# A change to a kernel

A Trainium2 kernel in raw Bass. Each change is traced through the code before it is run; then its result is given, and at the end why.

## The inputs

The reference program's inputs, by name, type and shape:

~~~text
L0_attn_a_x: float32 [8, 512, 256]
L0_attn_a_Wq: float32 [256, 1024]
L0_attn_a_Wk: float32 [256, 2048]
L0_attn_a_Wv: float32 [256, 2048]
L0_attn_a_Wb: float32 [256, 16]
L0_attn_a_Wa: float32 [256, 8]
L0_attn_a_A_log: float32 [8]
L0_attn_a_dt_bias: float32 [8]
L0_attn_a_conv_q_w: float32 [1024, 1, 4]
L0_attn_a_conv_k_w: float32 [2048, 1, 4]
L0_attn_a_conv_v_w: float32 [2048, 1, 4]
L0_attn_a_Wg: float32 [256, 1024]
L0_attn_a_norm_w: float32 [128]
L0_attn_a_Wo: float32 [1024, 256]
L0_attn_b_Wq: float32 [256, 2048]
L0_attn_b_Wk: float32 [256, 512]
L0_attn_b_Wv: float32 [256, 512]
L0_attn_b_Wg: float32 [2048, 4]
L0_attn_b_Wd: float32 [512, 4]
L0_attn_b_Wo: float32 [2048, 256]
L0_ffn_W1: float32 [512, 256]
L0_ffn_b1: float32 [512]
L0_ffn_W2: float32 [512, 512]
L0_ffn_b2: float32 [512]
L0_ffn_W3: float32 [256, 512]
L0_ffn_b3: float32 [256]
~~~

## The kernel

This version passes the check below. Parts that the changes do not touch are left out, as marked.

~~~python
from contextlib import ExitStack
import numpy as np
import concourse.bass as bass
from concourse import mybir
ACT = mybir.ActivationFunctionType
ALU = mybir.AluOpType
F32 = mybir.dt.float32
F32R = mybir.dt.float32r
AX_X = mybir.AxisListType.X
P = 128
B, L, D = 8, 512, 256
KD = D // P
TT = L // P
H = 8
NJ = 2
C = 64
# ... lines 17 to 19 left out
LN_EPS = 1e-5
# ... lines 21 to 23 left out
HKV, G = 4, 4
UNREACHED = 1.0e28
NLEV = 7
CONSTS = {}
# ... lines 28 to 34 left out
def constants():
    m = np.zeros((P, NCONST), np.float32)
    def put(name, a):
        lo, hi = CONSTS[name]
# ... lines 39 to 51 left out
    for l in range(NLEV):
        s = 1 << l
        for n in range(C):
            pair = n // s
# ... lines 56 to 66 left out
        self.eng, self.sem, self.n, self.base = eng, sem, 0, 0
# ... lines 68 to 75 left out
    def turn(self, base, n=0):
        self.base, self.n = base, n
def build_tables(nc, io, sems):
    BH = B * H
    with ExitStack() as ctx:
        def sb(name, shape, dtype=F32):
            return ctx.enter_context(nc.sbuf_tensor(name, shape, dtype))
        def ps(name, shape):
            return ctx.enter_context(nc.psum_tensor(name, shape, F32))
# ... lines 85 to 87 left out
        heads = sb("t_heads", [C, 2 * H])
        x = sb("t_x", [P, TT, D])
        xn = sb("t_xn", [P, TT, D])
# ... lines 91 to 93 left out
        eps = sb("t_eps", [P, 1])
# ... lines 95 to 109 left out
        wh_hi, wh_lo = (sb(f"t_wh_{n}", [P, KD * NB, P], F32R) for n in ("hi", "lo"))
# ... lines 111 to 116 left out
        def columns(first):
            return ab[:].rearrange("p b (c n) -> p b n c", n=NAB)[:, :, first:first + H, :]
        block = ctx.enter_context(nc.Block())
        @block.sync
        def _(sp):
            sp.dma_start(const[:], io["consts"]).then_inc(s["t_const"], 16)
            sp.dma_start(w_ab[:], io["w_ab"].rearrange("(k p) n -> p k n", p=P)).then_inc(s["t_const"], 16)
            sp.dma_start(heads[:], io["head_ab"].partition_broadcast(C)).then_inc(s["t_const"], 16)
            def load_head(h):
                sp.dma_start(wh[:], io["w_heads"][bass.ds(h, 1)].rearrange("a p k n c -> p (a k n) c")).then_inc(s["t_wh"], 16)
            def store_head(h):
                sp.wait_ge(s["t_split"], 2 * h + 2)
                for i, piece in enumerate((wh_hi, wh_lo)):
                    sp.dma_start(io["ws_d"][bass.ds(h, 1), i:i + 1].rearrange("a i p n c -> p (a i n) c"),
                                 piece[:].bitcast(F32)).then_inc(s["t_ws"], 16)
            load_head(0)
            with sp.Fori(0, B) as b:
                sp.wait_ge(s["t_xn"], b + 1)
                sp.dma_start(x[:], io["x"][bass.ds(b, 1)].rearrange("a (m p) d -> p (a m) d", p=P)).then_inc(s["t_x"], 16)
                store_head(b)
                load_head(b + 1)
                sp.wait_ge(s["t_xT"], b + 1)
                sp.dma_start(io["xT_d"][bass.ds(b, 1)].rearrange("a p k l -> p (a k) l"), xT[:]).then_inc(s["t_out"], 16)
            store_head(H)
            sp.wait_ge(s["t_ws"], 32 * (H + 1) + 1)
            sp.wait_ge(s["t_tab"], 1)
            sp.dma_start(io["tab_d"].rearrange("b h p k -> p (b h) k"), tab[:].rearrange("p h k c -> p h (k c)")).then_inc(s["t_out"], 16)
            sp.wait_ge(s["t_out"], 16 * B + 16 + 1)
        @block.gpsimd
        def _(pool):
            nc.gpsimd.memset(eps[:], LN_EPS).then_inc(s["t_init"], 1)
            nc.gpsimd.memset(tab[:], 0.0).then_inc(s["t_init"], 1)
            for i, name in enumerate(("t_xn", "t_out", "t_tr", "t_sig", "t_ws")):
                nc.gpsimd.memset(start[:, i:i + 1], 0.0).then_inc(s[name], 1)
            def split_head(h):
                pool.wait_ge(s["t_wh"], 16 * h + 16)
                pool.wait_ge(s["t_ws"], 32 * h + 1)
                nc.gpsimd.tensor_tensor(wh_hi[:], wh[:], cc["ones"].unsqueeze(1).to_broadcast([P, KD * NB, P]), ALU.mult).then_inc(s["t_split"], 1)
                pool.wait_ge(s["t_split"], 2 * h + 1)
                nc.gpsimd.tensor_tensor(wh_lo[:], wh[:], wh_hi[:], ALU.subtract).then_inc(s["t_split"], 1)
            pool.wait_ge(s["t_const"], 48)
            with pool.Fori(0, H + 1) as h:
                split_head(h)
        @block.tensor
        def _(pe):
# ... lines 162 to 185 left out
        def _(act):
            act.wait_ge(s["t_init"], 2)
            act.wait_ge(s["t_const"], 48)
            nc.scalar.activation(heads[:, H:2 * H], heads[:, H:2 * H], ACT.Exp).then_inc(s["t_A"], 1)
            with act.Fori(0, B) as b:
                act.wait_ge(s["t_mv"], b + 1)
                nc.scalar.activation(rstd[:], mv[:, :, 1], ACT.Sqrt, bias=eps[:]).then_inc(s["t_std"], 1)
                act.wait_ge(s["t_tr"], b + 2)
                act.wait_ge(s["t_out"], 16 * b + 1)
                nc.scalar.activation(xT[:], ps_x[:], ACT.Copy).then_inc(s["t_xT"], 1)
                act.wait_ge(s["t_ab"], b + 1)
                nc.scalar.activation(ab[:, bass.ds(b, 1), :], ps_ab[0:C, 0:NC * NAB].unsqueeze(1), ACT.Copy).then_inc(s["t_sig"], 1)
            act.wait_ge(s["t_sig"], B + 1)
            for j in range(NJ):
                nc.scalar.activation(by_batch(beta[:, j]), columns(j * H), ACT.Sigmoid).then_inc(s["t_beta"], 1)
            act.wait_ge(s["t_abs"], 1)
            nc.scalar.activation(a_exp[:], a_abs[:], ACT.Exp, scale=-1.0).then_inc(s["t_exp"], 1)
            act.wait_ge(s["t_sum"], 1)
            v = [ps_tab[:, i, 0:BH * NC].rearrange("p (h c) -> p h c", c=NC) for i in range(4)]
            nc.scalar.activation(tab[:, :, 1, :], v[0], ACT.Exp).then_inc(s["t_dec"], 1)
            nc.scalar.activation(tab[:, :, 3, :], v[1], ACT.Exp).then_inc(s["t_dec"], 1)
            nc.scalar.activation(tab[:, :, 2, :], v[2], ACT.Exp).then_inc(s["t_dec"], 1)
            nc.scalar.activation(tab[:, :, 0, :], v[3], ACT.Copy).then_inc(s["t_dec"], 1)
        @block.vector
        def _(dve):
# ... lines 211 to 260 left out
NB = 6
def delta_rule(nc, io, sems):
    with ExitStack() as ctx:
        def sb(name, shape, dtype=F32):
            return ctx.enter_context(nc.sbuf_tensor(name, shape, dtype))
        def ps(name, shape):
            return ctx.enter_context(nc.psum_tensor(name, shape, F32))
        def two(name, shape, dtype=F32):
# ... lines 269 to 275 left out
        x_hi, x_lo = (sb(f"g_x_{i}", [P, KD, L], F32R) for i in ("hi", "lo"))
        w_hi, w_lo = (two(f"g_w_{i}", [P, KD, NB, P], F32R) for i in ("hi", "lo"))
# ... lines 278 to 296 left out
        U = two("g_U", [P, NC, P])
# ... lines 298 to 317 left out
        on = sb("g_on", [P, TT, P])
        oT = sb("g_oT", [P, L])
# ... lines 320 to 343 left out
        block = ctx.enter_context(nc.Block())
        @block.sync
        def _(sp):
# ... lines 347 to 351 left out
            def weights(h, par):
# ... lines 353 to 355 left out
                sp.dma_start(taps[par][:], io["taps"][bass.ds(h, 1)].rearrange("a p n t -> p (a n) t")).then_inc(s[f"d_w{par}"], 16)
            def turn(u, par, b, h):
                sp.wait_ge(s["d_tabfree"], u + 1)
                sp.dma_start(tab[par][:].rearrange("p k c -> p (k c)"), io["tab_d"][bass.ds(b, 1), bass.ds(h, 1)]
                             .rearrange("a h p k -> p (a h k)")).then_inc(s[f"d_tab{par}"], 16)
                sp.dma_start(g_low[par][C:P, :], io["tab_d"][bass.ds(b, 1), bass.ds(h, 1), 0:C, 4 * NC:5 * NC]
                             .rearrange("a h p k -> p (a h k)")).then_inc(s[f"d_tab{par}"], 16)
                sp.wait_ge(s["d_proj"], NB * u + 1)
                sp.wait_ge(s["d_conv"], 5 * u + 1)
                weights(h + 1, 1 - par)
                store(u)
            weights(0, 0)
            sp.wait_ge(s["d_zero2"], 1)
            with sp.Fori(0, B) as b:
                sp.wait_ge(s["d_xsplit"], 2 * b + 1)
                sp.dma_start(xT[:], io["xT_d"][bass.ds(b, 1)].rearrange("a p k l -> p (a k) l")).then_inc(s["d_xT"], 16)
# ... lines 372 to 379 left out
        def _(pe):
# ... lines 381 to 390 left out
            def transposes(bank, src, n, sem):
                dst = by_chunk(bank)
                for c in range(n):
                    mm = M.transpose(dst[:, c, :], src(c), ident)
                mm.then_inc(sem, 1)
# ... lines 396 to 415 left out
            def lev_un(u, l, hf):
                pe.wait_ge(s["d_nus"], NL2 * u + 2 * l + hf + 1)
                for c in range(HC):
                    rows = C if l == NLEV - 1 and c else P
                    mm = M.matmul(lev[hf][0:rows, c, 0:C], T[0:rows, hf * HC + c, 0:rows], nu[0:rows, hf * HC + c, :], start=True, stop=True)
                mm.then_inc(s["d_un"], 1)
            def lev_T(u, o, l, hf):
                pe.wait_ge(s["d_U"], NL2 * u + 1 + 2 * l + hf + 1)
                for c in range(HC):
                    rows = C if l == NLEV - 2 and c else P
# ... lines 426 to 437 left out
            def chain_s(u, par, c, made):
# ... lines 439 to 446 left out
                dst = ob[(c % 2) * C:(c % 2 + 1) * C, c // 2, :]
# ... lines 448 to 457 left out
            def turn(u, par, pair, b, own=True, inverse=True):
                o = 1 - par
                made = u + 1 if inverse else u
                rows = lambda x: x[:].rearrange("p (c t) j -> p c (t j)", c=NC)
                if own:
                    pe.wait_ge(s["d_xsplit"], 2 * b + 3)
                    pe.wait_ge(s[f"d_w{par}"], 48 * pair + 48)
# ... lines 465 to 552 left out
                if own:
                    pe.wait_ge(s["d_qsq"], u + 1)
                    pe.wait_ge(s["d_knT"], 2 * u + 2)
                    dst = by_chunk(kq_b, C)
# ... lines 557 to 559 left out
                    for hf in (0, 1):
                        dst = by_chunk(gram_b[hf])
# ... lines 562 to 575 left out
        def _(act):
            A = nc.scalar.activation
            def silu(u, n):
                act.wait_ge(s["d_conv"], 5 * u + 1 + n + 1)
                dst = {K0: kT[:, :, 0], K1: kT[:, :, 1], V0: vT[:, :, 0], V1: vT[:, :, 1], QB: qT[:]}[n]
                if n == QB:
                    act.wait_ge(s["d_qg"], u + 1)
                A(dst, conv[n % 2][:], ACT.Silu).then_inc(s["d_silu"], 1)
# ... lines 584 to 598 left out
            def turn(u, par, pair=None, own=True, inverse=True):
                if own:
                    act.wait_ge(s[f"d_w{par}"], 48 * pair + 48)
# ... lines 602 to 670 left out
        def _(dve):
# ... lines 672 to 675 left out
            def convolve(u, par, n, first, last):
                y, x = conv[n % 2], BANK[n]
                for k in range(first, last):
# ... lines 679 to 681 left out
                    else:
                        dve.wait_ge(ch.sem, ch.base + conv_link[0])
# ... lines 684 to 695 left out
            def lev_add(u, o, l, hf):
                dst = blk(half(U[o], hf), l, 1)
                if l == 0:
# ... lines 699 to 701 left out
                    V.tensor_tensor(dst, dst, packed(half(nu, hf), l), ALU.add).then_inc(s["d_U"], 1)
                else:
                    dve.wait_ge(s["d_un"], NT2 * u + 2 * (l - 1) + hf + 1)
                    rows = C if l == NLEV - 1 else P
                    V.tensor_tensor(dst[0:rows], dst[0:rows], packed(lev[hf][:, :, 0:C], l)[0:rows], ALU.add).then_inc(s["d_U"], 1)
            def chain_R(u, par, c):
                dve.wait_ge(s["d_ks"], (NC - 1) * u + c)
                V.scalar_tensor_tensor(out=R[:], in0=chn[:, 0, :], scalar=ctab[par][:, 0, c:c + 1], in1=bv[par][:, c, :],
                                       op0=ALU.mult, op1=ALU.add).then_inc(s["d_R"], 1)
# ... lines 711 to 718 left out
            def finish_a(u, par):
                dve.wait_ge(s["d_osq"], u + 1)
                ch.link(V.tensor_reduce(oss[:], osq[:], AX_X, ALU.add))
                V.scalar_tensor_tensor(out=oden[:], in0=oss[:], scalar=1.0 / P, in1=qden[par][:], op0=ALU.mult, op1=ALU.add).then_inc(s["d_oden"], 1)
            def finish_b(u):
                dve.wait_ge(s["d_osd"], u + 1)
                ch.link(V.reciprocal(orec[:], osd[:]))
                V.tensor_tensor(on[:], ob[:], orec[:].unsqueeze(2).to_broadcast([P, TT, P]), ALU.mult).then_inc(s["d_on"], 1)
# ... lines 727 to 731 left out
            def turn(u, par, pair=None, own=True, inverse=True, base=None):
                ch.turn(u * PER if base is None else base)
                o = 1 - par
                if own:
                    dve.wait_ge(s[f"d_tab{par}"], 32 * pair + 32)
# ... lines 737 to 740 left out
                    V.tensor_tensor(gsum[:, 0], g, cc["le"].unsqueeze(1).to_broadcast([P, NC, C]), ALU.mult).then_inc(s["d_gm0"], 1)
                    V.tensor_tensor(gsum[:, 1], g, cc["gt"].unsqueeze(1).to_broadcast([P, NC, C]), ALU.mult).then_inc(s["d_gm"], 1)
# ... lines 743 to 747 left out
                if own:
                    dve.wait_ge(s[f"d_w{par}"], 48 * pair + 48)
# ... lines 750 to 779 left out
                for hf in (0, 1):
                    if inverse:
                        lev_mask(u, 5, hf)
                    if own:
                        dve.wait_ge(s["d_vtr"], 2 * u + 1 + hf)
                        V.tensor_tensor(half(bv[par], hf), by_chunk(vtr_b[hf]), tab[par][:, 0, hf * HC:(hf + 1) * HC].unsqueeze(2).to_broadcast([P, HC, P]),
# ... lines 786 to 790 left out
                for hf in (0, 1):
                    if inverse:
                        lev_add(u, o, 5, hf)
                    if own:
                        V.tensor_tensor(half(kn, hf), by_chunk(ktr_b[hf]), rk[:, hf * HC:(hf + 1) * HC].unsqueeze(2).to_broadcast([P, HC, P]),
# ... lines 796 to 801 left out
                if own:
                    dve.wait_ge(s["d_qsq"], u + 1)
                    ch.link(V.tensor_reduce(ssq[:], sqq[:], AX_X, ALU.add))
                    V.tensor_scalar(qden[par][:], ssq[:], NORM_GUARD, P * LN_EPS, ALU.max, ALU.mult)
# ... lines 806 to 809 left out
                if own:
# ... lines 811 to 813 left out
                    for hf in (0, 1):
                        dve.wait_ge(s["d_gram"], 2 * u + 1 + hf)
                        V.tensor_tensor(half(Lm, hf).rearrange("p c (t j) -> p c t j", j=NJ), by_chunk(gram_b[hf]).rearrange("p c (t j) -> p c t j", j=NJ),
                                        half(dm, hf).unsqueeze(3).to_broadcast([P, HC, C, NJ]), ALU.mult).then_inc(s["d_L"], 1)
                if own and PER != ch.n:
                    raise ValueError(f"links of one turn: {ch.n}")
            for t in (oT, knT[0], kend[0], bv[0], U[0], knT[1], kend[1], bv[1]):
# ... lines 821 to 825 left out
            with dve.Fori(0, B) as b:
# ... lines 827 to 831 left out
        @block.gpsimd
        def _(pool):
            G = nc.gpsimd
            def split_x(b):
                pool.wait_ge(s["d_xT"], 16 * b + 16)
                pool.wait_ge(s["d_proj"], b * (NB * H) + 1)
                flat = lambda t: t[:].rearrange("p k (m l) -> p (k m) l", l=P)
                one = cc["ones"].unsqueeze(1).to_broadcast([P, KD * TT, P])
                G.tensor_tensor(flat(x_hi), flat(xT), one, ALU.mult).then_inc(s["d_xsplit"], 1)
                pool.wait_ge(s["d_xsplit"], 2 * b + 2)
                G.tensor_tensor(flat(x_lo), flat(xT), flat(x_hi), ALU.subtract).then_inc(s["d_xsplit"], 1)
            def turn(u, par, pair):
                bc = lambda a: a.unsqueeze(2).to_broadcast([P, NC, C])
                pool.wait_ge(s[f"d_tab{par}"], 32 * pair + 32)
                pool.wait_ge(s["d_exp"], 3 * u + 1)
                G.tensor_tensor(dm[:], dm[:], bc(tab[par][:, 0, :]), ALU.mult).then_inc(s["d_dp"], 1)
                pool.wait_ge(s["d_exp"], 3 * u + 2)
                G.tensor_tensor(dmt[:], dmt[:], cc["reach"].unsqueeze(1).to_broadcast([P, NC, C]), ALU.mult).then_inc(s["d_dp"], 1)
                pool.wait_ge(s["d_o"], u + 1)
                G.tensor_tensor(ctab[par][:], tab[par][:, 1:3, :], cc["ones"][:, 0:2 * NC].rearrange("p (k c) -> p k c", k=2), ALU.mult)
                eye = cc["ident"].unsqueeze(1).to_broadcast([P, NC, P])
                G.tensor_tensor(U[par][:], eye, eye, ALU.mult).then_inc(s["d_init"], 1)
                pool.wait_ge(s["d_silu"], 5 * u + 1 + 5)
                pool.wait_ge(s["d_exp"], 3 * u + 3)
                G.tensor_tensor(qg[par][:], qT[:], gam[:], ALU.mult).then_inc(s["d_qg"], 1)
                pool.wait_ge(s["d_kn"], 2 * u + 2)
                G.tensor_tensor(kend[par][:], kn[:], tab[par][:, 3, :].unsqueeze(2).to_broadcast([P, NC, P]), ALU.mult).then_inc(s["d_kend"], 1)
                pool.wait_ge(s["d_bv"], 2 * u + 2)
                pool.wait_ge(s["d_gm"], u + 1)
                pool.wait_ge(s["d_tabfree"], u + 2)
                G.tensor_tensor(scrap[:, 0:1], scrap[:, 1:2], scrap[:, 1:2], ALU.mult).then_inc(s["d_tabfree"], 1)
# ... lines 863 to 868 left out
            for name, count in START.items():
                for _ in range(count):
# ... lines 871 to 874 left out
            with pool.Fori(0, B) as b:
# ... lines 876 to 884 left out
def feed_forward(nc, io, sems, p, src, dst, delta_out):
    with ExitStack() as ctx:
        def sb(name, shape, dtype=F32):
            return ctx.enter_context(nc.sbuf_tensor(f"{p}_{name}", shape, dtype))
        def ps(name, shape):
            return ctx.enter_context(nc.psum_tensor(f"{p}_{name}", shape, F32))
        def parts(name, shape):
            return tuple(sb(f"{name}_{i}", shape, F32R) for i in ("hi", "lo"))
        s = {n: sems[f"{p}_{n}"] for n in FFN_SEMS}
        ident = sb("ident", [P, P])
        F1, F2 = io["w1T"].shape[1], io["w2T"].shape[1]
        N1, N2 = F1 // P, F2 // P
        raw_a = sb("raw_a", [P, max(N1 * F2, H * D)])
        raw_1, raw_3 = sb("raw_1", [P, KD * F1]), sb("raw_3", [P, N2 * D])
        w1, w2, w3 = parts("w1", [P, KD, F1]), parts("w2", [P, N1, F2]), parts("w3", [P, N2, D])
        b1, b2, b3 = sb("b1", [P, N1]), sb("b2", [P, N2]), sb("b3", [P, D])
        wo = parts("wo", [P, H, D]) if delta_out else None
        oT = sb("oT", [P, H, L]) if delta_out else None
        o_hi, o_lo = parts("o", [P, H, L]) if delta_out else (None, None)
        x = [sb(f"x{i}", [P, TT, D]) for i in (0, 1)]
        xb = [sb(f"xb{i}", [P, TT, D]) for i in (0, 1)]
        xn = sb("xn", [P, TT, D])
        stats, mv, rstd, eps = sb("stats", [P, TT, 6]), sb("mv", [P, TT, 2]), sb("rstd", [P, TT]), sb("eps", [P, 1])
        mark, start = sb("mark", [P, 1]), sb("start", [P, 1])
        x_hi, x_lo = parts("xT", [P, KD, L])
        hs = sb("hs", [P, N1, L])
        h1_hi, h1_lo = parts("h1", [P, N1, L])
        h2_hi, h2_lo = parts("h2", [P, N2, L])
        wide = [ps(f"wide{i}", [P, 2, D]) for i in (0, 1)]
        xps = [ps(f"xps{i}", [P, L]) for i in (0, 1)]
        hid = [ps(f"hid{i}", [P, L]) for i in range(4)]
        rows = lambda ap: ap.rearrange("a (m p) d -> p (a m) d", p=P)
        flat = lambda t: t[:].rearrange("p k n -> p (k n)")
        assert N1 == N2 == 4
        weights = ([(wo, raw_a, "wo_in")] if delta_out else []) + [(w1, raw_1, "w1_in"), (w2, raw_a, "w2_in"), (w3, raw_3, "w3_in")]
        READY = {name: i + 1 for i, (_, _, name) in enumerate(weights)}
        def turns(eng, body):
            body(0, 0, True, 2)
            with eng.Fori(0, (B - 4) // 2) as bp:
                for par in (1, 0):
                    body(bp * 2 + 2 - par, par, False, 2)
            body(B - 3, 1, False, 2)
            body(B - 2, 0, False, 1)
            body(B - 1, 1, False, 0)
        block = ctx.enter_context(nc.Block())
        @block.sync
        def _(sp):
            def load(b, par):
                sp.dma_start(x[par][:], rows(io[src][bass.ds(b, 1)])).then_inc(s[f"x{par}"], 16)
            def load_heads(b):
                sp.dma_start(oT[:], io["oT_d"][bass.ds(b * H + 3, H)].rearrange("h p l -> p h l")).then_inc(s["oT"], 16)
            def store(b, par):
                sp.wait_ge(s["y"], 2 * b + 3)
                sp.dma_start(rows(io[dst][bass.ds(b, 1)]), xb[par][:]).then_inc(s["out"], 16)
            def rows_of(name):
                return io[name].rearrange("(k p) n -> p k n", p=P)
            load(0, 0)
            if delta_out:
                sp.dma_start(raw_a[:, 0:H * D].rearrange("p (h d) -> p h d", h=H), rows_of("wo_a")).then_inc(s["wo_in"], 16)
                load_heads(0)
            sp.dma_start(ident[:], io["consts"][:, CONSTS["ident"][0]:CONSTS["ident"][1]]).then_inc(s["id"], 16)
            sp.dma_start(raw_1[:].rearrange("p (k n) -> p k n", k=KD), rows_of("w1T")).then_inc(s["w1_in"], 16)
            sp.dma_start(b1[:], io["b1"]).then_inc(s["bias"], 16)
            sp.dma_start(b2[:], io["b2"]).then_inc(s["bias"], 16)
            sp.dma_start(b3[:], io["b3"].partition_broadcast(P)).then_inc(s["bias"], 16)
            load(1, 1)
            sp.dma_start(raw_3[:].rearrange("p (k n) -> p k n", k=N2), rows_of("w3T")).then_inc(s["w3_in"], 16)
            if delta_out:
                sp.wait_ge(s["w_lo"], READY["wo_in"])
            sp.dma_start(raw_a[:, 0:N1 * F2].rearrange("p (k n) -> p k n", k=N1), rows_of("w2T")).then_inc(s["w2_in"], 16)
            if delta_out:
                sp.wait_ge(s["o_lo"], H)
                load_heads(1)
            def turn(b, par, first, more):
                if more == 2:
                    sp.wait_ge(s["xb"], b + 1)
                    sp.wait_ge(s["xn"], b + 1)
                    load(b + 2, par)
                    if delta_out:
                        sp.wait_ge(s["o_lo"], H * b + 2 * H)
                        load_heads(b + 2)
                if not first:
                    store(b - 1, 1 - par)
            turns(sp, turn)
            store(B - 1, 1)
            sp.wait_ge(s["out"], 16 * B)
        @block.tensor
        def _(pe):
            M = nc.tensor
            def product(out, terms):
                n = 0
                for hi, lo, moving_hi, moving_lo in terms:
                    for a, c in ((hi, moving_hi), (lo, moving_hi), (hi, moving_lo)):
                        mm = M.matmul(out, a, c, start=(n == 0), stop=(n == 3 * len(terms) - 1))
                        n += 1
                return mm
            def project_out(b, first):
                pe.wait_ge(s["o_lo"], H * b + H)
                for m in range(TT):
                    if not first and m % 2 == 0:
                        pe.wait_ge(s["y"], 2 * b - 2 + m // 2)
                    at = slice(m * P, (m + 1) * P)
                    mm = product(wide[m // 2][:, m % 2, :], [(o_hi[:, h, at], o_lo[:, h, at], wo[0][:, h, :], wo[1][:, h, :]) for h in range(H)])
                    if m % 2:
                        mm.then_inc(s["wo"], 1)
            def turn_rows(b):
                pe.wait_ge(s["xn"], b + 1)
                for k in range(KD):
                    for m in range(TT):
                        mm = M.transpose(xps[k][:, m * P:(m + 1) * P], xn[:, m, k * P:(k + 1) * P], ident[:])
                    mm.then_inc(s["tr"], 1)
            def layer_one(b, first):
                pe.wait_ge(s["x_hi"], KD * b + KD)
# ... lines 998 to 1004 stand in the diff
                at = slice(n * P, (n + 1) * P)
                product(hid[n][:], [(w2[0][:, k, at], w2[1][:, k, at], h1_hi[:, k, :], h1_lo[:, k, :]) for k in range(N1)]).then_inc(s["l2"], 1)
            def layer_three(b):
                pe.wait_ge(s["h2_lo"], N2 * b + N2)
                if not delta_out:
                    pe.wait_ge(s["y"], 2 * b + 1)
                for m in range(TT):
                    at = slice(m * P, (m + 1) * P)
                    mm = product(wide[m // 2][:, m % 2, :], [(h2_hi[:, k, at], h2_lo[:, k, at], w3[0][:, k, :], w3[1][:, k, :]) for k in range(N2)])
                    if m % 2:
                        mm.then_inc(s["l3"], 1)
            def turn(b, par, first, more):
                if first:
                    pe.wait_ge(s["w_lo"], READY["w1_in"])
                layer_one(b, first)
                if first:
                    pe.wait_ge(s["w_lo"], READY["w3_in"])
                else:
                    layer_three(b - 1)
                if more and delta_out:
                    project_out(b + 1, first)
                pe.wait_ge(s["h1_lo"], N1 * b + N1)
                for n in range(N2):
                    if more and n == N2 - 1:
                        turn_rows(b + 1)
                    layer_two(n)
            if delta_out:
                pe.wait_ge(s["w_lo"], READY["wo_in"])
                project_out(0, True)
            pe.wait_ge(s["id"], 16)
            turn_rows(0)
            turns(pe, turn)
            layer_three(B - 1)
        @block.scalar
        def _(act):
            A = nc.scalar.activation
            def norm(b):
                act.wait_ge(s["mv"], b + 1)
                A(rstd[:], mv[:, :, 1], ACT.Sqrt, bias=eps[:]).then_inc(s["std"], 1)
            def columns(b):
                for k in range(KD):
                    act.wait_ge(s["tr"], KD * b + k + 1)
                    A(x_hi[:, k, :], xps[k][:], ACT.Copy).then_inc(s["x_hi"], 1)
            def heads(b, hs_):
                for h in hs_:
                    A(o_hi[:, h, :], oT[:, h, :], ACT.Copy).then_inc(s["o_hi"], 1)
            def relu(b, n, bias, done, free, first, sem):
                act.wait_ge(s[done], 4 * b + n + 1)
                if not first:
# ... lines 1054 to 1065 stand in the diff
                    act.wait_ge(s["wo"], 2 * b + 4)
# ... lines 1067 to 1084 stand in the diff
                act.wait_ge(s[name], 16)
                A(flat(pair[0]), raw[:, 0:pair[0].shape[1] * pair[0].shape[2]], ACT.Copy).then_inc(s["w_hi"], 1)
            split(0)
            if delta_out:
                act.wait_ge(s["oT"], 16)
                heads(0, range(H))
                split(1)
            norm(0)
            columns(0)
            for i in range(2 if delta_out else 1, len(weights)):
                split(i)
            act.wait_ge(s["bias"], 48)
            if delta_out:
                act.wait_ge(s["oT"], 32)
                act.wait_ge(s["wo"], 2)
                act.wait_ge(s["o_lo"], H)
                heads(1, range(H))
            turns(act, turn)
        @block.vector
        def _(dve):
            V = nc.vector
            ch = Chain(dve, s["dve"])
            ADD = 2 if delta_out else 0
            PER = TT + 1 + TT + ADD
            def norm(b, par):
                ch.turn(b * PER)
                dve.wait_ge(s[f"x{par}"], 8 * b - 8 * par + 16)
                for i in range(ADD):
                    dve.wait_ge(s["wo"], 2 * b + 1 + i)
                    t = x[par][:, 2 * i:2 * i + 2, :]
                    ch.link(V.tensor_tensor(t, t, wide[i][:], ALU.add))
                V.memset(mark[:], 0.0).then_inc(s["xin"], 1)
                for m in range(TT):
                    ch.link(V.bn_stats(stats[:, m, :], x[par][:, m, :]))
                V.memset(mark[:], 0.0)
                for m in range(TT):
                    ins = V.bn_aggr(mv[:, m, :], stats[:, m, :])
                ins.then_inc(s["mv"], 1)
                dve.wait_ge(s["std"], b + 1)
                ch.link(V.reciprocal(rstd[:], rstd[:]))
                for m in range(TT):
                    ch.link(V.tensor_scalar(xn[:, m, :], x[par][:, m, :], mv[:, m, 0:1], rstd[:, m:m + 1], ALU.subtract, ALU.mult))
                V.memset(mark[:], 0.0).then_inc(s["xn"], 1)
                assert ch.n == PER
            def columns(b):
# ... lines 1130 to 1143 stand in the diff
                    dve.wait_ge(s["l3"], 2 * b + 1 + i)
# ... lines 1145 to 1202 stand in the diff
                if split:
                    heads(b + 2, (4, 5))
                second(1)
# ... lines 1206 to 1221 stand in the diff
        def sb(name, shape):
            return ctx.enter_context(nc.sbuf_tensor(f"a_{name}", shape, F32))
        def ps(name, shape):
            return ctx.enter_context(nc.psum_tensor(f"a_{name}", shape, F32))
        s = {n: sems[f"a_{n}"] for n in ATTN_SEMS}
        const = sb("const", [P, NCONST])
        cc = {k: const[:, lo:hi] for k, (lo, hi) in CONSTS.items()}
        ident = cc["ident"]
        NQ, NK = HKV * G, HKV
        GW = G * P + 2 * P
        SCALE = float(P) ** -0.5
        TAIL = TT - 1
        wqT, wvT = sb("wqT", [P, NQ, D]), sb("wvT", [P, NK, D])
        wg, wd = sb("wg", [P, NQ, HKV]), sb("wd", [P, NK, HKV])
        wqg, wvd = sb("wqg", [P, KD, HKV]), sb("wvd", [P, KD, HKV])
        w = sb("w", [P, KD, GW])
        wo = sb("wo", [P, G, D])
        xin, x, xn = sb("xin", [P, TT, D]), sb("x", [P, TT, D]), sb("xn", [P, TT, D])
        stats, mv, rstd, eps = sb("stats", [P, TT, 6]), sb("mv", [P, TT, 2]), sb("rstd", [P, TT]), sb("eps", [P, 1])
        mark, start = sb("mark", [P, G * TT + 2]), sb("start", [P, 8])
        xT = sb("xT", [P, KD, L])
        sig, brow, pen, krow = (sb(n, [HKV, L]) for n in ("sig", "brow", "pen", "krow"))
        kb = sb("kb", [P, HKV, L])
        bias = sb("bias", [P, TT, L])
        kT, v, vtail = sb("kT", [P, L]), sb("v", [P, TT, P]), sb("vtail", [TAIL, P])
        qT = [sb(f"qT{i}", [P, L]) for i in (0, 1)]
        pr = [sb(f"pr{i}", [P, TT, L]) for i in (0, 1)]
        low = [sb(f"low{i}", [P, TT]) for i in (0, 1)]
# ... lines 1250 to 1253 left out
        oT = sb("oT", [P, G, L])
# ... lines 1255 to 1261 left out
        first = [0, L, 2 * L - P, 3 * L - 3 * P]
        block = ctx.enter_context(nc.Block())
        def loop(eng, turn, before=None, after=None):
# ... lines 1265 to 1272 left out
            with eng.Fori(0, B - 1) as b:
                batch(b, False)
            batch(B - 1, True)
        @block.sync
        def _(sp):
            rows = lambda ap: ap.rearrange("a (m p) d -> p (a m) d", p=P)
            def load_x(b):
                sp.dma_start(xin[:], rows(io[src][bass.ds(b, 1)])).then_inc(s["xin"], 16)
            def load_w(n):
                sp.dma_start(w[:], io["w_groups"][bass.ds(n, 1)].rearrange("a p k n -> p (a k) n")).then_inc(s["w"], 16)
            def load_wo(n):
                sp.dma_start(wo[:], io["wo_b"][bass.ds(n * G * P, G * P)].rearrange("(g p) d -> p g d", p=P)).then_inc(s["wo"], 16)
# ... lines 1285 to 1291 left out
            def before(b, last):
                if not last:
                    sp.wait_ge(s["xn"], b + 1)
                    sp.wait_ge(s["xc"], b + 1)
                    load_x(b + 1)
            def turn(b, n, t, nxt):
                follow = 0 if isinstance(n, int) else n + 1
                sp.wait_ge(s["q"], G * t + G)
                load_w(follow)
                sp.wait_ge(s["y"], 2 * t + 2)
                load_wo(follow)
            def after(b, last):
                sp.wait_ge(s["xadd"], 2 * HKV * b + 2 * HKV + 1)
                sp.dma_start(rows(io[dst][bass.ds(b, 1)]), x[:]).then_inc(s["out"], 16)
            loop(sp, turn, before, after)
            sp.wait_ge(s["out"], 16 * B + 1)
            sp.wait_ge(s["w"], 16 * B * HKV + 16)
            sp.wait_ge(s["wo"], 16 * B * HKV + 16)
        @block.tensor
        def _(pe):
            M = nc.tensor
            def pro_transposes(b):
                pe.wait_ge(s["xn"], b + 1)
                for k, bank in ((0, pa), (1, pb)):
                    for m in range(TT):
                        mm = M.transpose(bank[:, m * P:(m + 1) * P], xn[:, m, k * P:(k + 1) * P], ident)
                    mm.then_inc(s["tr"], 1)
            def pro_rows(b):
# ... lines 1320 to 1324 left out
                mm.then_inc(s["rows"], 1)
# ... lines 1326 to 1361 left out
            def values(t, g):
                pe.wait_ge(s["pta"], 2 * G * t + 2 * g + 2)
                pe.wait_ge(s["ptv"], G * t + g + 1)
                pe.wait_ge(s["oT"], G * t + g + 1)
# ... lines 1366 to 1370 left out
            def turn(b, n, t, nxt):
# ... lines 1372 to 1411 left out
                pe.wait_ge(s["wo"], 16 * t + 16)
                pe.wait_ge(s["oT"], G * t + G + 1)
# ... lines 1414 to 1433 left out
        def _(act):
            A = nc.scalar.activation
            def pro_std(b):
                act.wait_ge(s["mv"], b + 1)
                A(rstd[:], mv[:, :, 1], ACT.Sqrt, bias=eps[:]).then_inc(s["std"], 1)
            def pro_columns(b):
                act.wait_ge(s["tr"], 2 * b + 1)
# ... lines 1441 to 1458 left out
            def head_out(t, g):
                act.wait_ge(s["pv"], G * t + g + 1)
                A(oT[:, g, :], out[:], ACT.Copy).then_inc(s["oT"], 1)
# ... lines 1462 to 1495 left out
        def _(dve):
# ... lines 1497 to 1500 left out
            def pro_norm(b):
                pch.turn(b * PRO)
                dve.wait_ge(s["xin"], 16 * b + 16)
# ... lines 1504 to 1513 left out
                V.memset(mark[:, G * TT + 1:G * TT + 2], 0.0).then_inc(s["xn"], 1)
            def pro_columns(b):
                dve.wait_ge(s["tr"], 2 * b + 2)
                V.tensor_copy(xT[:, 1, :], pb[:]).then_inc(s["xTv"], 1)
            def pro_bias(b):
                pch.turn(b * PRO, 2 * TT + 1)
                dve.wait_ge(s["rows"], b + 1)
# ... lines 1521 to 1527 left out
                V.scalar_tensor_tensor(out=krow[:], in0=brow[:], scalar=1.0 / SCALE, in1=pen[:], op0=ALU.mult, op1=ALU.add).then_inc(s["krow"], 1)
# ... lines 1529 to 1535 left out
            def logits(t, g):
                for i in range(TT):
                    dve.wait_ge(s["sc"], G * TT * t + g * TT + i + 1)
                    V.memset(mark[:, g * TT + i:g * TT + i + 1], 0.0)
                    V.tensor_tensor_reduce(pr[g % 2][:, i, 0:width(i)], sc[i % 2][:, 0:width(i)], bias[:, i, 0:width(i)],
                                           -SCALE, 3.0e38, ALU.add, ALU.min, low[g % 2][:, i:i + 1]).then_inc(s["lg"], 1)
# ... lines 1542 to 1553 left out
            def turn(b, n, t, nxt):
                kbn = kb[:, bass.ds(n, 1), :]
                dve.wait_ge(s["kba"], 2 * b + 2)
                V.tensor_tensor(diag(bias),
                                kbn.rearrange("p a (m k) -> p (a m) k", m=TT), cc["causal"].unsqueeze(1).to_broadcast([P, TT, P]), ALU.min).then_inc(s["bd"], 1)
# ... lines 1559 to 1591 left out
                for i, bank in enumerate((pa, pb)):
                    dve.wait_ge(s["y"], 2 * t + 1 + i)
                    xi = x[:, 2 * i:2 * i + 2, :]
                    V.tensor_tensor(xi, xi, bank[:].rearrange("p (m d) -> p m d", m=2), ALU.add).then_inc(s["xadd"], 1)
# ... lines 1596 to 1609 left out
        def _(pool):
            Gp = nc.gpsimd
            Gp.memset(eps[:], LN_EPS)
            Gp.memset(fl[:], 0.0)
            for i, name in enumerate(("lg", "oT", "xadd", "out", "init")):
                Gp.memset(start[:, i:i + 1], 0.0).then_inc(s[name], 1)
            Gp.memset(start[:, 5:6], 0.0).then_inc(s["pinit"], 1)
            pool.wait_ge(s["pinit"], 1)
            def before(b, last):
                pool.wait_ge(s["xin"], 16 * b + 16)
                pool.wait_ge(s["out"], 16 * b + 1)
                Gp.tensor_tensor(x[:], xin[:], start[:, 0:1].unsqueeze(2).to_broadcast([P, TT, D]), ALU.add).then_inc(s["xc"], 1)
            def turn(b, n, t, nxt):
                pool.wait_ge(s["kba"], 2 * b + 2)
                pool.wait_ge(s["kbv"], 2 * b + 2)
                pool.wait_ge(s["lg"], G * TT * t + 1)
                zero = start[:, 0:1].unsqueeze(2)
                for i in range(1, TT):
                    ins = Gp.tensor_tensor(bias[:, i:i + 1, 0:i * P], kb[:, bass.ds(n, 1), 0:i * P], zero.to_broadcast([P, 1, i * P]), ALU.add)
                ins.then_inc(s["bp"], 1)
            loop(pool, turn, before)
# ... lines 1631 to 1633 left out
STAGES = [
    (T_SEMS, build_tables),
    (D_SEMS, delta_rule),
    ([f"f_{n}" for n in FFN_SEMS], lambda nc, io, sems: feed_forward(nc, io, sems, "f", "x", "x1_d", True)),
    ([f"a_{n}" for n in ATTN_SEMS], lambda nc, io, sems: attention(nc, io, sems, "x1_d", "x2_d")),
    ([f"h_{n}" for n in FFN_SEMS], lambda nc, io, sems: feed_forward(nc, io, sems, "h", "x2_d", "out", False)),
]
def build(nc, io):
    for names, stage in STAGES:
        with ExitStack() as ctx:
            sems = {n: ctx.enter_context(nc.semaphore(n)) for n in names}
            stage(nc, io, sems)
            if stage is not STAGES[-1][1]:
                with nc.Block() as block:
                    @block.sync
                    def _(sp):
                        for sem in sems.values():
                            sp.sem_clear(sem)
def kernel(**inputs):
# ... lines 1653 to 1658 left out
    def heads(w):
        n = w.shape[1] // (H * P)
        return w.reshape(KD, P, n, H, P).transpose(3, 1, 0, 2, 4)
# ... lines 1662 to 1684 left out
    io = {k: nc.dram_tensor(k, v.shape, mybir.dt.from_np(v.dtype), kind="ExternalInput").ap() for k, v in arrays.items()}
# ... lines 1686 to 1695 left out
~~~

## The check

Each version is built for the chip and then run in the instruction-level simulator with its race detector on. The run must end, and the outputs must be finite and agree with the reference within bounds. A version can fail by a data race, a semaphore race, a deadlock, NaN or inf, wrong values, a read of memory that it has not written, or a refusal by the build. The simulator fills memory that was never written with NaN and refuses most reads of bytes that still belong to an earlier tile.

## Change 1, to the kernel above

~~~diff
--- before.py
+++ after.py
@@ -998,7 +998,7 @@
                 pe.wait_ge(s["x_lo"], KD * b + KD)
                 for n in range(N1):
                     if not first:
-                        pe.wait_ge(s["h2v" if n % 2 else "h2a"], 2 * b - 2 + n // 2 + 1)
+                        pe.wait_ge(s["h2"], N2 * b - N2 + n + 1)
                     at = slice(n * P, (n + 1) * P)
                     product(hid[n][:], [(w1[0][:, k, at], w1[1][:, k, at], x_hi[:, k, :], x_lo[:, k, :]) for k in range(KD)]).then_inc(s["l1"], 1)
             def layer_two(n):
@@ -1054,12 +1054,15 @@
                     act.wait_ge(s[free[0]], 4 * b + free[1] + n + 1)
                 A(hs[:, n, :], hid[n][:], ACT.Relu, bias=bias[:, n:n + 1]).then_inc(s[sem], 1)
             def high(b, n, hi, have, sem):
-                act.wait_ge(s[have], 2 * b + n // 2 + 1)
+                act.wait_ge(s[have], 4 * b + n + 1)
                 A(hi[:, n, :], hs[:, n, :], ACT.Copy).then_inc(s[sem], 1)
+            def second(b, n):
+                relu(b, n, b2, "l2", ("h1_lo", 0), False, "h2")
+                high(b, n, h2_hi, "h2", "h2_hi")
             def turn(b, par, first, more):
-                for n in (0, 2):
-                    relu(b, n, b1, "l1", ("h2_lo", -4), first, "h1a")
-                    high(b, n + 1, h1_hi, "h1v", "h1ah")
+                for n in range(N1):
+                    relu(b, n, b1, "l1", ("h2_lo", -4), first, "h1")
+                    high(b, n, h1_hi, "h1", "h1_hi")
                 split = delta_out and more == 2
                 if split:
                     act.wait_ge(s["oT"], 16 * b + 48)
@@ -1067,18 +1070,18 @@
                     heads(b + 2, (0, 1))
                 if more:
                     norm(b + 1)
-                relu(b, 0, b2, "l2", ("h1_lo", 0), False, "h2a")
+                second(b, 0)
                 if split:
                     heads(b + 2, (2, 3))
-                high(b, 1, h2_hi, "h2v", "h2ah")
+                second(b, 1)
                 if split:
                     heads(b + 2, (4, 5))
-                relu(b, 2, b2, "l2", ("h1_lo", 0), False, "h2a")
+                second(b, 2)
                 if split:
                     heads(b + 2, (6, 7))
                 if more:
                     columns(b + 1)
-                high(b, 3, h2_hi, "h2v", "h2ah")
+                second(b, 3)
             act.wait_ge(s["eps"], 1)
             def split(i):
                 pair, raw, name = weights[i]
@@ -1130,14 +1133,13 @@
                 for k in range(KD):
                     dve.wait_ge(s["x_hi"], KD * b + k + 1)
                     V.tensor_tensor(x_lo[:, k, :], xps[k][:], x_hi[:, k, :], ALU.subtract).then_inc(s["x_lo"], 1)
-            def relu(b, n, bias, done, free, first, sem):
-                dve.wait_ge(s[done], 4 * b + n + 1)
-                if not first:
-                    dve.wait_ge(s[free[0]], 4 * b + free[1] + n + 1)
-                V.tensor_scalar(hs[:, n, :], hid[n][:], bias[:, n:n + 1], 0.0, ALU.add, ALU.max).then_inc(s[sem], 1)
-            def high(b, n, hi, have, sem):
-                dve.wait_ge(s[have], 2 * b + n // 2 + 1)
-                V.tensor_copy(hi[:, n, :], hs[:, n, :]).then_inc(s[sem], 1)
+            def low(b, n, hi, lo, have, sem):
+                dve.wait_ge(s[have], 4 * b + n + 1)
+                V.tensor_tensor(lo[:, n, :], hs[:, n, :], hi[:, n, :], ALU.subtract).then_inc(s[sem], 1)
+            def heads(b, hs_):
+                for h in hs_:
+                    dve.wait_ge(s["o_hi"], H * b + h + 1)
+                    V.tensor_tensor(o_lo[:, h, :], oT[:, h, :], o_hi[:, h, :], ALU.subtract).then_inc(s["o_lo"], 1)
             def result(b, par):
                 dve.wait_ge(s["xb"], b + 1)
                 for i in (0, 1):
@@ -1145,58 +1147,14 @@
                     t = xb[par][:, 2 * i:2 * i + 2, :]
                     V.tensor_tensor(t, t, wide[i][:], ALU.add).then_inc(s["y"], 1)
             def turn(b, par, first, more):
-                for n in (0, 2):
-                    high(b, n, h1_hi, "h1a", "h1vh")
-                    relu(b, n + 1, b1, "l1", ("h2_lo", -4), first, "h1v")
+                second = lambda n: low(b, n, h2_hi, h2_lo, "h2_hi", "h2_lo")
+                split = delta_out and more == 2
+                for n in range(N1):
+                    low(b, n, h1_hi, h1_lo, "h1_hi", "h1_lo")
                 if not first:
                     result(b - 1, 1 - par)
                 if more:
                     norm(b + 1, 1 - par)
-                high(b, 0, h2_hi, "h2a", "h2vh")
-                relu(b, 1, b2, "l2", ("h1_lo", 0), False, "h2v")
-                high(b, 2, h2_hi, "h2a", "h2vh")
-                if more:
-                    columns(b + 1)
-                relu(b, 3, b2, "l2", ("h1_lo", 0), False, "h2v")
-            def split(i):
-                pair, raw, _ = weights[i]
-                dve.wait_ge(s["w_hi"], i + 1)
-                V.tensor_tensor(flat(pair[1]), raw[:, 0:pair[0].shape[1] * pair[0].shape[2]], flat(pair[0]), ALU.subtract).then_inc(s["w_lo"], 1)
-            dve.wait_ge(s["eps"], 1)
-            split(0)
-            if delta_out:
-                split(1)
-            norm(0, 0)
-            columns(0)
-            for i in range(2 if delta_out else 1, len(weights)):
-                split(i)
-            dve.wait_ge(s["bias"], 48)
-            turns(dve, turn)
-            result(B - 1, 1)
-        @block.gpsimd
-        def _(pool):
-            G = nc.gpsimd
-            G.memset(eps[:], LN_EPS).then_inc(s["eps"], 1)
-            G.memset(start[:], 0.0).then_inc(s["y"], 1)
-            def heads(b, hs_):
-                for h in hs_:
-                    pool.wait_ge(s["o_hi"], H * b + h + 1)
-                    G.tensor_tensor(o_lo[:, h, :], oT[:, h, :], o_hi[:, h, :], ALU.subtract).then_inc(s["o_lo"], 1)
-            def low(b, n, hi, lo, have, sem):
-                pool.wait_ge(s[have[n % 2]], 2 * b + n // 2 + 1)
-                G.tensor_tensor(lo[:, n, :], hs[:, n, :], hi[:, n, :], ALU.subtract).then_inc(s[sem], 1)
-            def keep(b, par, first):
-                pool.wait_ge(s["xin"], b + 1)
-                if not first:
-                    pool.wait_ge(s["out"], 16 * b - 16)
-                G.tensor_tensor(xb[par][:], x[par][:], b3[:].unsqueeze(1).to_broadcast([P, TT, D]), ALU.add).then_inc(s["xb"], 1)
-            def turn(b, par, first, more):
-                for n in range(N1):
-                    low(b, n, h1_hi, h1_lo, ("h1vh", "h1ah"), "h1_lo")
-                if more:
-                    keep(b + 1, 1 - par, first)
-                split = delta_out and more == 2
-                second = lambda n: low(b, n, h2_hi, h2_lo, ("h2vh", "h2ah"), "h2_lo")
                 if split:
                     heads(b + 2, (0, 1, 2, 3))
                 second(0)
@@ -1206,16 +1164,44 @@
                 if split:
                     heads(b + 2, (6, 7))
                 second(2)
+                if more:
+                    columns(b + 1)
                 second(3)
+            def split(i):
+                pair, raw, _ = weights[i]
+                dve.wait_ge(s["w_hi"], i + 1)
+                V.tensor_tensor(flat(pair[1]), raw[:, 0:pair[0].shape[1] * pair[0].shape[2]], flat(pair[0]), ALU.subtract).then_inc(s["w_lo"], 1)
+            dve.wait_ge(s["eps"], 1)
+            split(0)
             if delta_out:
                 heads(0, range(H))
+                split(1)
+            norm(0, 0)
+            columns(0)
+            for i in range(2 if delta_out else 1, len(weights)):
+                split(i)
+            if delta_out:
+                heads(1, range(H))
+            turns(dve, turn)
+            result(B - 1, 1)
+        @block.gpsimd
+        def _(pool):
+            G = nc.gpsimd
+            G.memset(eps[:], LN_EPS).then_inc(s["eps"], 1)
+            G.memset(start[:], 0.0).then_inc(s["y"], 1)
+            def keep(b, par, first):
+                pool.wait_ge(s["xin"], b + 1)
+                if not first:
+                    pool.wait_ge(s["out"], 16 * b - 16)
+                G.tensor_tensor(xb[par][:], x[par][:], b3[:].unsqueeze(1).to_broadcast([P, TT, D]), ALU.add).then_inc(s["xb"], 1)
+            def turn(b, par, first, more):
+                if more:
+                    keep(b + 1, 1 - par, first)
             pool.wait_ge(s["bias"], 48)
             keep(0, 0, True)
-            if delta_out:
-                heads(1, range(H))
             turns(pool, turn)
 FFN_SEMS = ["x0", "x1", "oT", "id", "bias", "wo_in", "w1_in", "w2_in", "w3_in", "w_hi", "w_lo", "o_hi", "o_lo", "y", "out", "wo", "xn", "tr",
-            "x_hi", "x_lo", "l1", "l2", "l3", "h1a", "h1v", "h1ah", "h1vh", "h1_lo", "h2a", "h2v", "h2ah", "h2vh", "h2_lo",
+            "x_hi", "x_lo", "l1", "l2", "l3", "h1", "h1_hi", "h1_lo", "h2", "h2_hi", "h2_lo",
             "mv", "std", "xin", "xb", "eps", "dve"]
 def attention(nc, io, sems, src, dst):
     with ExitStack() as ctx:
~~~

### Trace

1. Hunks in order.
 - PE `layer_one`: the `h2a`/`h2v` wait on `hid[n]` becomes `h2 >= N2*b - N2 + n + 1`.
 - ACT: `high` counts 4 per batch, `second` is new, and ACT now does every ReLU and every hi copy (`hs`, `h1_hi`, `h2_hi`; semaphores `h1`, `h1_hi`, `h2`, `h2_hi`).
 - DVE: `relu`/`high` go; `low` and `heads` arrive from Pool (`h1_lo`, `h2_lo`, `o_lo`); its `bias` wait goes.
 - Pool: keeps only the two memsets and `keep` (`xb`).
 - `FFN_SEMS`: new names.

2. Names and operands. Every new name (`h1`, `h1_hi`, `h2`, `h2_hi`) is in the list, and no printed use of `h1a`, `h1v`, `h2ah` and the like remains. DVE subtracting into an F32R tile has a model in the `x_lo` line, and ACT writing F32R has one in `x_hi`. All `low` operands are in SBUF and start at partition 0, so they share a quadrant. `b1` and `b2` are now read by ACT only, after `act.wait_ge(s["bias"], 48)`; `b3` is read by Pool after its own wait of 48.

3. Is `hs[n]` safe? At b=0, n=0: `relu` waits l1>=1 and writes; `high` waits h1>=1 and raises h1_hi to 1; DVE `low` waits h1_hi>=1 and raises h1_lo to 1. `second(0,0)` waits l2>=1 and h1_lo>=1 before it rewrites `hs[0]`. At b=3, n=2: `relu` waits l1>=15 and h2_lo>=11, which is DVE's last read of batch 2's slice. At b=7, n=3 the value is h2_lo>=28. Ordered by `("h2_lo", -4)`.

4. Are the hi and lo tiles overwritten under PE? `h1_hi` of batch b follows l1 of batch b, issued after `layer_two(b-1)`; the Trainium skill's TensorE page says MATMULs complete in program order. `h2_hi` follows l2 of batch b, after `layer_three(b-1)`. The lo tiles are written after the matching hi counts. `hid[n]`: `layer_one` waits h2 at 4b-4+n+1, and `layer_two` follows `h1_lo >= N1*b + N1`. Only ACT reads these banks now.

5. Do `heads` deadlock? DVE's `heads(b+2,(0,1,2,3))` needs o_hi of heads 2 and 3, which ACT makes after `second(b,0)`. That needs l2>=4b+1, hence h1_lo>=4b+4, which DVE finished at the start of its turn. ACT's `norm(b+1)` follows `heads(b+2,(0,1))`, which waits oT>=16b+48 and `wo >= 2b+4`. `project_out(b+1)` needs y from `result(b-1)`, which DVE runs before `norm(b+1)`. `columns(b+1)` needs tr, which PE makes after `layer_two(2)`, itself not waiting on DVE's `second`. No cycle forms.

6. Prologue with `delta_out`. DVE: split(0), heads(0), split(1), norm(0), columns(0), splits 2 and 3, heads(1). ACT runs the same order. SP reloads `raw_a` after w_lo>=1 and loads heads 1 after o_lo>=8; ACT's heads(1) waits oT>=32, wo>=2, o_lo>=8. PE's `project_out(1)` waits o_lo>=16. Each count is produced. Without `delta_out`, READY["w1_in"] is 1 and DVE runs split(0), norm, columns, splits 1 and 2, which also works.

7. Does `y` lose an order with Pool's memset now that `o_lo` is not Pool's? `result(0)` waits xb>=1, raised by `keep(0)`, which Pool issues after the memset that raises y. That chain still ties the first y to the later ones.

8. What order left with Pool's removed work? Before, `keep(b+1)` stood ahead of Pool's h2 `low` calls in the same turn, so h2_lo of batch b, `layer_three(b)`, `result(b)` and `store(b)` all came after the `out` wait in `keep(b+1)`. Now Pool's only outgoing signal in the turns is `xb`.

9. Is `store(b)` still behind `pool.wait_ge(s["out"], 16 * b - 16)` of `keep(b+1)`, which with argument b+1 is out>=16b? SP's turn b+1 with more==2 does `sp.wait_ge(s["xb"], b + 1)`, there xb>=b+2, before `store(b)`. xb = b+2 is `keep(b+1)` itself. For turns 1 to 5 (turn B-3 = 5 has more 2) that line closes it: `store(0)` to `store(4)`.

10. Turn 6 has more 1, so SP skips the xb wait and goes to `store(5)`, which waits only y>=13. That y comes from `result(5)`, which waits xb>=6 (that is `keep(5)`) and l3>=12. `keep(6)`, run in Pool's turn 5, waits out>=80, meaning stores 0 to 4. Does any other path lead from `keep(6)` to `store(5)`? xb>=7 is waited on only by `result(6)`, in DVE turn 7; SP has no further load. PE and ACT never wait on xb. h2_lo of batch 5 now comes from DVE, which waits on ACT only. No path exists.

11. Values. `keep(5)` guarantees out>=64. `store(4)` adds 16 towards 80 and `store(5)` adds 16 more on the same semaphore, with nothing making SP wait for `store(4)` to land. The DMA page of the Trainium skill says that two DMAs in flight on one semaphore can satisfy a wait with a mixture of both DMAs' increments, and that completion is not FIFO per issuing engine. So out>=80 can be met by part of `store(4)` plus part of `store(5)`, after which `keep(6)` may overwrite `xb[0]` while `store(4)` still reads it.

12. The same holds one turn later: `store(6)` waits for `result(6)`, thus `keep(6)`, while `keep(7)` waits out>=96 for stores 0 to 5; `store(6)` can be issued before that wait passes. The final `sp.wait_ge(s["out"], 16 * B)` takes all increments and is sound.

13. Could long timing distance close this? `store(5)` comes about a turn after `store(4)`, so values would probably come out right in an ordinary run. That is distance, not order, and the race detector asks for order. Loads keep `x0` and `x1` apart, in keeping with the one-semaphore-per-slot rule.

14. Weighing. The arithmetic, tile reuse and deadlock checks close. The open place is `out` in the last turns of the first feed-forward stage: `keep(6)`'s wait can be met by different stores' increments. A data race on `xb[0]` would only follow from that mixture, so the forecast is a semaphore race first; what remains uncertain is whether the detector counts two DMAs of one queue as unordered.

Verdict before the run: it fails with a semaphore race (chance of passing: 25 in 100).

### Result

The version failed with a semaphore race.

~~~text
SemaphoreRace: SP (I-3454) increments semaphore 197:f_out from 80 to 96 and is not ordered after Pool (I-6004)'s wait for it >= 80, which can be met by SP (I-3452) (incremented it to 80) and also by this update: on hardware the wait may pass after either.
~~~

## Trying a fix

Step 10 found this: SP I-3454 is `store(5)`, 80 to 96; I-3452 is `store(4)`; Pool I-6004 is the `out` wait of `keep(6)`. Step 12 gives the twin, `store(6)` against `keep(7)`. SP must wait for `xb` in every turn, before its store.

~~~diff
--- before.py
+++ after.py
@@ -957,6 +957,6 @@
                 load_heads(1)
             def turn(b, par, first, more):
+                sp.wait_ge(s["xb"], b + 1)
                 if more == 2:
-                    sp.wait_ge(s["xb"], b + 1)
                     sp.wait_ge(s["xn"], b + 1)
                     load(b + 2, par)
~~~

Turn 6 then waits for xb>=7 before `store(5)`, and turn 7 for xb>=8 before `store(6)`, so each store follows the Pool wait it could have disturbed. `keep(6)` needs stores 0 to 4 and `keep(7)` stores 0 to 5, all issued earlier, and Pool raises `xb` eight times, so no deadlock should follow. Both feed-forward stages use this code. The remaining risk is another lost order that the first message hid. Chance of passing: 90 in 100.

The patched version passed the check.

The run confirms that waiting for `xb` before `store(5)` and `store(6)` leaves nothing that the check reports; the patched version was not run on a chip. It cures the fault. Turns 6 and 7 alone lacked the wait; turns 0 to 5 already had it. Given up is `store(5)` overlapping `keep(6)`, and `store(6)` overlapping `keep(7)`. The second feed-forward stage is mended by the same line.

## Why change 1 failed

The deciding rule is in the check's message and in the DMA page of the Trainium skill: two DMAs in flight on one semaphore can fill a count before the earlier has landed. In the passing kernel Pool ran `low` for `h2_lo` after `keep(b + 1)`, so `layer_three(b)`, `result(b)` and `store(b)` all followed its wait. A chip could overwrite `xb[0]` under `store(4)`; not run.

The trace in hindsight. The forecast was right. Steps 8 to 11 decided it. One loose phrase is false: step 10's "DVE, which waits on ACT only" holds for `low`, but DVE's turn 5 also runs `result(4)`, waiting `xb` >= 5 and `l3`, and `norm(6)`, waiting `x0` and `wo`. These waits, and those of SP's loads behind DVE's and ACT's work, reach `keep(5)` at most, so the conclusion stands. The doubt in step 14, whether two DMAs of one queue count as unordered, is settled by the message. That step places the fault in the first feed-forward stage, but the second runs the same code and has the same gap. Step 12's second place is not named by the message; the printed lines bear it out. The patched version closes it too: `store(6)` now waits for `xb` >= 8, hence for `keep(7)`.

To carry over. When work moves off an engine, list what its later signals ordered behind its earlier waits, and recheck each DMA semaphore wait in the peeled last turns, where a loop's own waits may be skipped: the next DMA on that semaphore must be issued after the wait, or after the DMAs that the wait counts have landed.
